# A change to a kernel

A Trainium2 kernel in raw Bass. Each change is traced through the code before it is run; then its result is given, and at the end why.

## The inputs

From the reference program:

~~~python
kernel_name = 'mk_flamingo_gated_d2_seqx_r8_1b9f37'
~~~

The reference program's inputs, by name, type and shape:

~~~text
x: float32 [16, 128, 256]
ctx_1024: float32 [16, 128, 128]
mask_BxS2_bf1: bool [16, 128]
g_xattn: float32 [2]
g_ffn: float32 [2]
L0_xattn_Wq: float32 [256, 2048]
L0_xattn_Wk: float32 [128, 2048]
L0_xattn_Wv: float32 [128, 2048]
L0_xattn_Wo: float32 [2048, 256]
L0_xattn_gq: float32 [128]
L0_xattn_gk: float32 [128]
L0_ffn_gate_W_packed: int32 [2048, 128]
L0_ffn_gate_scales: float32 [2048, 8]
L0_ffn_up_W_packed: int32 [2048, 128]
L0_ffn_up_scales: float32 [2048, 8]
L0_ffn_down_W_packed: int32 [256, 1024]
L0_ffn_down_scales: float32 [256, 64]
L1_xattn_Wq: float32 [256, 2048]
L1_xattn_Wk: float32 [128, 1024]
L1_xattn_Wv: float32 [128, 1024]
L1_xattn_Wo: float32 [2048, 256]
L1_ffn_W_router: float32 [8, 256]
L1_ffn_W_sgate: float32 [1, 256]
L1_ffn_Ws_gate_up: float32 [256, 1408]
L1_ffn_Ws_down: float32 [704, 256]
L1_ffn_We_gate_up: float32 [8, 256, 352]
L1_ffn_We_down: float32 [8, 176, 256]
~~~

## The kernel

This version passes the check below. Parts that the changes do not touch are left out, as marked.

~~~python
from contextlib import ExitStack
import concourse.bass as bass
from concourse import mybir
F32 = mybir.dt.float32
F32R = mybir.dt.float32r
I32 = mybir.dt.int32
U8 = mybir.dt.uint8
F8 = mybir.dt.float8e3
ALU = mybir.AluOpType
ACT = mybir.ActivationFunctionType
AX = mybir.AxisListType
P = 128
B = 16
D = 256
KD = D // P
H = 16
GB = 4
G = B // GB
N = GB * P
QH = 4
NQ = H // QH
EPS = 1e-5
MASKED = -float(2 ** 100)
SKV = 8
I_SH, I_MOE, E = 704, 176, 8
NF0 = 2048
def f32(ap):
    return ap.bitcast(F32)
class Core:
    def __init__(self, nc, ctx):
        self.nc, self.ctx = nc, ctx
        self.x = self.sb("x_sb", [P, B, D])
        self.ident = self.sb("ident", [P, P])
        self.gates = self.sb("gates", [P, 4])
        self.half = self.sb("half", [P, 16])
        self.bn, self.mv, self.rstd = self.sb("bn", [P, GB, 6]), self.sb("mv", [P, 7, GB]), self.sb("rstd", [P, GB])
        self.bank = [ctx.enter_context(nc.psum_tensor(f"bank{i}", [P, N], F32)) for i in range(8)]
        self.sems = []
        self.x_loaded = self.sem("x_loaded_first"), self.sem("x_loaded_rest")
    def sem(self, name):
        self.sems.append(self.nc.alloc_semaphore(name))
        return self.sems[-1]
    def recycle_semaphores(self, kept):
        self.nc.clear_and_free_semaphores([s for s in self.sems if s not in kept])
        self.sems = list(kept)
        self.nc.all_engine_barrier()
    def sb(self, name, shape, dt=F32):
        return self.ctx.enter_context(self.nc.sbuf_tensor(name, shape, dt))
    def two_views(self, name, shape, ctx):
        offset = (self.nc.sbuf_base + 31) // 32 * 32
        rounded = ctx.enter_context(self.nc.sbuf_tensor(f"{name}_lo", shape, F32R))
        return self.nc.alloc_sbuf_tensor_at(f"{name}_raw", shape, F32, offset=offset), rounded
def three_pass(nc, out, w, x, start, stop):
    nc.tensor.matmul(out, w[0], x[0], start=start, stop=False)
    nc.tensor.matmul(out, w[0], x[1], start=False, stop=False)
    return nc.tensor.matmul(out, w[1], x[0], start=False, stop=stop)
class TokenNorm:
    def __init__(self, nc, core, name, tiles=None):
        self.nc, self.core = nc, core
        self.bn, self.mv, self.rstd = tiles or (core.bn, core.mv, core.rstd)
        self.stats_ready, self.halves_ready, self.moments_ready, self.rstd_ready = self.sems = [
            core.sem(f"{n}_{name}") for n in ("stats_ready", "halves_ready", "moments_ready", "rstd_ready")]
# ... lines 63 to 77 left out
    def root(self, pool, m):
        pool.wait_ge(self.moments_ready, m + 1)
        self.nc.gpsimd.tensor_tensor(self.rstd[:, :], self.mv[:, 1, :], self.core.half[:, 0:GB], ALU.pow).then_inc(self.rstd_ready, 1)
    def normalise(self, dve, m, xn, ready):
        dve.wait_ge(self.rstd_ready, m + 1)
        for b in range(GB):
            last = self.nc.vector.tensor_scalar(xn[:, b, :], flat(self.core.x[:, bass.ds(m * GB + b, 1), :]), self.mv[:, 0, b:b + 1],
                                                self.rstd[:, b:b + 1], ALU.subtract, ALU.mult)
        last.then_inc(ready, 1)
def credit(name):
    return {"k_summed": 2, "pc_ready": 1, "out_read": 1}.get(name, 0)
def flat(ap):
    return ap.rearrange("p a b -> p (a b)")
class EarlyWeights:
    def __init__(self, nc, core, offset, a):
        def at(name, shape, first):
            return nc.alloc_sbuf_tensor_at(name, shape, F32, offset=offset + 4 * first)
        self.v, self.k, self.o = at("v_early", [P, SKV * P], 0), at("k_early", [P, SKV * P], SKV * P), at("o_early", [P, H, D], 2 * SKV * P)
        self.ctx = at("ctx_early", [P, B, P], 2 * SKV * P + H * D)
        self.loaded = {n: core.sem(f"{n}_early_loaded") for n in "vkoc"}
        self.a = a
    def load(self, sp):
        a = self.a
        sp.dma_start(self.v[:, :], a["L1_xattn_Wv"]).then_inc(self.loaded["v"], 16)
        sp.dma_start(self.k[:, :], a["L1_xattn_Wk"]).then_inc(self.loaded["k"], 16)
        sp.dma_start(self.ctx[:, :, :], a["ctx_1024"].rearrange("b s c -> s b c")).then_inc(self.loaded["c"], 16)
        sp.dma_start(self.o[:, :, :], a["L1_xattn_Wo"].rearrange("(h d) e -> d h e", d=P)).then_inc(self.loaded["o"], 16)
def prepare_attention(nc, core, layer, Wq, Wk, Wv, Wo, w, a, early, norm):
# ... lines 106 to 110 left out
    with ExitStack() as ctx:
        def sb(name, shape, dt=F32):
            return ctx.enter_context(nc.sbuf_tensor(f"{name}_p{layer}", shape, dt))
        def sem(name):
            return core.sem(f"{name}_p{layer}")
# ... lines 116 to 139 left out
        def is_product(n):
            return units[n][0] in ("vo", "m")
        def before(n):
            return sum(is_product(k) == is_product(n) for k in range(n))
        with nc.Block() as block:
# ... lines 145 to 167 left out
                def _(pool):
                    nc.gpsimd.memset(core.ident[:, :], 0.0).then_inc(zeroed, 1)
                    nc.gpsimd.memset(core.half[:, :], -0.5).then_inc(made, 1)
                    pool.wait_ge(zeroed, 1)
                    nc.gpsimd.affine_select(out=core.ident[:, :], in_=core.ident[:, :], compare_op=ALU.not_equal,
                                            fill=1.0, base=0, pattern=[[-1, P]], channel_multiplier=1).then_inc(ident_made, 1)
                    pool.wait_ge(made, 1)
                    pool.wait_ge(raw_hi, 2)
                    nc.gpsimd.tensor_tensor(w["q"][1][:, 1, :], q_raw[:, 1, :], f32(w["q"][0][:, 1, :]), ALU.subtract)
            else:
                @block.gpsimd
                def _(pool):
                    norm.root(pool, 0)
# ... lines 181 to 219 left out
            def target(kind, i, part):
                if kind == "vo":
                    return flat(w["vo"][part][:, 2 * i:2 * i + 2, :])
                return w["q"][part].rearrange("p k (h c) -> p h k c", c=P)[:, 2 * i:2 * i + 2, :, :]
            def bank_view(n, kind):
                return core.bank[n % 8][:, :].rearrange("p (h k c) -> p h k c", h=2, k=KD) if kind == "m" else core.bank[n % 8][:, :]
            @block.scalar
            def _(act):
# ... lines 228 to 230 left out
                for n, (kind, i) in enumerate(units):
                    if layer == 0 and units[n] in as_loaded:
                        k = as_loaded.index(units[n])
                        act.wait_ge(loaded_q[k], 16)
                        nc.scalar.activation(w["q"][0][:, k, :], q_raw[:, k, :], ACT.Copy).then_inc(raw_hi, 1)
# ... lines 236 to 250 left out
            def _(dve):
# ... lines 252 to 265 left out
                for n, (kind, i) in enumerate(units):
                    if not is_product(n):
                        continue
                    if layer == 0 and units[n] == as_loaded[0]:
                        dve.wait_ge(raw_hi, 1)
                        nc.vector.tensor_tensor(w["q"][1][:, 0, :], q_raw[:, 0, :], f32(w["q"][0][:, 0, :]), ALU.subtract)
# ... lines 272 to 274 left out
                if layer == 0:
                    dve.wait_ge(raw_hi, KD + 1)
                    nc.vector.tensor_tensor(w["k"][1][:, :], k_raw[:, :], f32(w["k"][0][:, :]), ALU.subtract)
def quad_order(layer, j):
    text = """
        K0 S1 Kc0 X0 EX0 Sm1 W0 R0 Kq0 K1 K2 W1 Rp0 K3 EX1 Kc1 Kq1 Kc2 Kr0 Kc3 X1 T0 R1 Th0 Kq2 S2 Kr1 Tl0 Kq3
        Q0 C0 Rp1 T1 Q1 Kr2 S3 Qv0 Kr3 Sm2 Ch0 KN0 QT0 Cl0 Th1 Qv1 KH0 Qq0 W2 EX2 Sm3 QTc0 Tl1 Q2 R2 Qr0 EX3 C1
        Rp2 Qq1 QT1 Qv2 Q3 Ch1 R3 Qr1 T2 QTc1 Cl1 Qv3 Qq2 Qr2 KT0 Th2 KH1 Tl2 CT0 KTc0 W3 KH2 KT1 Rp3 QT2 C2 Qq3
        KH3 LNA0 KTc1 E0 QTc2 Ch2 E1 T3 KT2 Th3 KTc2 KT3 KTc3 Qp0 Qp1 Qp2 Cl2 QT3 Tl3 QTc3 LNB0 C3 Qr3 Ch3
        CT1 Cl3 Qp3 CN0 S4 Sm4""" if layer == 0 else """
        X0 X1 NX0 NX1 EX0 S1 Sm1 Q0 R0 Rp0 Qc0 EX1 W0 LNA0 NA0 RQ0 Q1 R1 Rp1 W1 T0 S2 Th0 Tl0 RT0 RQ1 W2 C0 T1 W3 S3 Sm2 Qc1 EX2 R2 Rp2
        Th1 Tl1 Ch0 Cl0 RK0 RL0 C1 Sm3 E0 T2 E1 Ch1 Cl1 Th2 Tl2 PL0 EX3 Q2 Q3 R3 Rp3 SC0 SC1 Qc2 LNB0 NB0 RS0 Qc3 C2 Ch2 Cl2 T3 Th3 Tl3
        S4 Sm4 C3 SC2 SC3 Ch3 Cl3 CN0"""
    only = {"LNA": 2, "LNB": 2, "X": 3, "CT": 2, "CN": NQ - 1, "E": NQ, "NA": 1, "NB": 1, "NX": 2, "RT": 2, "RL": 2, "RS": 2,
            "RQ": 3, "RK": 3, "PL": 3, "SC": 3}
    order = []
    for word in text.split():
        name, i = word.rstrip("01234"), int(word[-1])
        if only.get(name, j) == j:
            order.append((name, i % GB, j + i // GB))
    return order
ROUTE = ("SR", "NA", "NB", "NX", "RT", "RL", "RS", "RQ", "RK", "PL", "SC")
NEXT = ("LNA", "LNB", "X", "CT", "CN")
PROJ = ("K", "Kc", "Kq", "Kr", "KN", "KH", "KT", "KTc", "Q", "Qc", "Qv", "Qq", "Qr", "Qp", "QT", "QTc")
RING = ("X", "CT", "K", "Q", "KT", "QT", "SR", "NX", "RT", "RK", "XF")
DRAINED = {"Kc": "K", "Qc": "Q", "Qv": "Q", "KTc": "KT", "QTc": "QT", "RL": "RT", "PL": "RK"}
def orders_of(layer):
    def each(j, *names):
        return [(name, i, j) for i in range(4) for name in names]
    pre = NQ - 1
    start = [("LNA", 0, pre)] if layer == 0 else []
    start += [("LNB", 0, pre)]
    if layer == 0:
        start += [("CT", 0, pre), ("CT", 1, pre)] + [("K", 0, pre), ("Kc", 0, pre), ("K", 1, pre), ("Kc", 1, pre), ("Kq", 0, pre), ("Kr", 0, pre), ("K", 2, pre), ("Kc", 2, pre),
                                                    ("Kq", 1, pre), ("Kr", 1, pre), ("K", 3, pre), ("Kc", 3, pre)] + [(n, i, pre) for i in (2, 3) for n in ("Kq", "Kr")]
    start += [("X", 0, pre), ("X", 1, pre)]
    if layer == 0:
        start += [("KN", 0, pre)] + each(pre, "KH") + [("Q", 0, pre), ("Qv", 0, pre)]
        for i in range(4):
            start += [("Q", i + 1, pre)] * (i < 3) + [("Qq", i, pre), ("QT", i, pre), ("QTc", i, pre), ("Qr", i, pre), ("Qp", i, pre)]
            start += [("Qv", i + 1, pre)] * (i < 3)
        start += each(pre, "KT", "KTc")
    else:
        start += each(pre, "Q", "Qc") + [("SR", 0, pre)]
    start += [("S", 0, NQ), ("Sm", 0, NQ), ("CN", 0, pre)]
    start += [s for s in quad_order(layer, NQ) if s[0] not in ("W", "E") and s[0] not in ROUTE]
    body = [s for j in range(1, NQ + 1) for s in quad_order(layer, j)]
    last = [s for j in range(1, NQ) for s in quad_order(layer, j)
            if s[0] not in NEXT and not (j == NQ - 1 and s[0] in PROJ) and s[2] < NQ]
    if layer == 1:
        for i, behind in ((0, ("Tl", 2, NQ - 1)), (1, ("Cl", 2, NQ - 1))):
            last.insert(last.index(behind) + 1, ("SH", i, NQ))
    if layer == 0:
        last += [("LNF", 0, NQ)] + each(NQ, "W")
    else:
        last += [("SH", 2, NQ), ("W", 0, NQ), ("XF", 0, NQ), ("SH", 3, NQ), ("W", 1, NQ), ("XF", 1, NQ), ("W", 2, NQ), ("SH", 4, NQ), ("W", 3, NQ), ("SH", 5, NQ)]
    last += [("E", 0, NQ), ("E", 1, NQ)]
    return {"start": start, "plain": [s for s in body if s[0] not in ROUTE], "body": body, "last": last}
def attention(nc, core, layer, w, a, gate_up, norm, norm_after, packed, router):
    L = layer
    ctx_dram = a["ctx_1024"]
    with ExitStack() as ctx:
        def sb(name, shape, dt=F32):
            return ctx.enter_context(nc.sbuf_tensor(f"{name}_a{L}", shape, dt))
        def pair(name, shape):
            return [sb(f"{name}_{p}", shape, F32R) for p in ("hi", "lo")]
        sems = {}
        def sem(name):
            if name not in sems:
                sems[name] = core.sem(f"{name}_a{L}")
            return sems[name]
        q = sb("q", [P, 2, QH, N])
        probs = sb("probs", [P, 2, QH, P])
        pt = pair("pt", [P, QH * P])
        pc = pair("pc", [P, 2, GB, QH, P])
        xt = w["xt"] if L == 1 else pair("xt", [P, KD, N])
        cn = pair("cn", [P, GB, P])
        ctx_raw = sb("ctx_raw", [P, GB, P])
# ... lines 353 to 372 left out
        root = float(P) ** -0.5
        def out_of(b):
            return out_bank[b // 2][:, b % 2 * D:(b % 2 + 1) * D]
        def quads(g, j):
            return g * NQ + j
        def nth(per, m, i):
            return m * per + (i + 1)
        def round_of(name, g, j):
            if name in PROJ:
                return quads(g, j + 1)
            if name in NEXT:
                return g + 1
            if name in ROUTE:
                return max(g - 1, 0)
            if name == "E":
                return g
            return quads(g, j)
        per = {"X": 2, "CT": 2, "K": 4, "Q": 4, "KT": 4, "QT": 4, "NX": 2, "SR": 1, "RT": 1, "RK": 1, "XF": 2}
        filled = {n: sem(f"{n.lower()}_filled") for n in per if n not in ROUTE and n != "XF"}
        released = {"X": sem("x_split"), "CT": sem("ct_split"), "K": sem("k_copied"), "KT": sem("kt_copied"),
                    "Q": sem("q_tok_copied" if L == 0 else "q_copied"), "QT": sem("q_copied")}
        orders = orders_of(L)
        rings = {}
        for part, order in orders.items():
# ... lines 397 to 416 left out
        with nc.Block() as block:
            @block.sync
            def _(sp):
                def load(g):
                    src = ctx_dram[bass.ds(g * GB, GB)].rearrange("b s c -> s b c")
                    sp.dma_start(ctx_raw[:, :, :], src).then_inc(sem("ctx_loaded"), 16)
# ... lines 423 to 425 left out
                with sp.Fori(1, G) as g:
                    sp.wait_ge(sem("cn_ready"), g)
                    load(g)
                sp.wait_ge(filled["Q"], 4 * G * NQ)
                if L == 0:
                    packed.load(sp)
# ... lines 432 to 434 left out
            def _(pe):
                def bank_free(part, g, step):
                    ring, slots = rings[part]
                    at = ring.index(step)
                    if at < 2 and part == "start":
                        return proj_bank[slots[step]]
                    before, gb = (ring, g) if at >= 2 else (rings["body"][0], g - 1)
                    n, i, j = before[at - 2]
                    pe.wait_ge(released[n], nth(per[n], round_of(n, gb, j), i))
                    return proj_bank[slots[step]]
                def step(part, g, name, i, j):
# ... lines 446 to 464 left out
                    elif name == "K":
                        if i % 2 == 0:
                            pe.wait_ge(sem("ct_split"), nth(2, g + (j + 1) // NQ, i // 2))
                        t = (j + 1) % NQ
                        cols = slice(t * QH * P, (t + 1) * QH * P)
                        last = three_pass(nc, bank[:, :], [c[:, i, :] for c in ct], [k[:, cols] for k in w["k"]], True, True)
                    elif name == "Q":
                        if i == 0:
                            pe.wait_ge(sem("x_split"), nth(2, g + (j + 1) // NQ, 1))
                        h = (j + 1) % NQ * QH + i
                        cols = slice((j + 1) % NQ * QH * P, ((j + 1) % NQ + 1) * QH * P)
                        for k in range(KD if L == 0 else 0):
                            last = three_pass(nc, bank[:, :], [a[:, k, i * P:(i + 1) * P] for a in xt], [a[:, k, cols] for a in w["q"]],
                                              k == 0, k == KD - 1)
                        for k in range(KD if L == 1 else 0):
                            last = three_pass(nc, bank[:, :], [a[:, k, h * P:(h + 1) * P] for a in w["q"]], [a[:, k, :] for a in xt],
                                              k == 0, k == KD - 1)
                    elif name == "KT":
# ... lines 483 to 489 left out
                    elif name == "S":
# ... lines 491 to 495 left out
                        if L == 1:
                            batch = (g + j // NQ) * GB + i
                            bias = w["bias"][:, bass.ds(batch * P, P)].unsqueeze(1).to_broadcast([P, QH, P])
                            nc.tensor.matmul(bank[:, :], w["bias_row"][:, :], bias, start=True, stop=False)
                            keys = w["ctx_t"][:, bass.ds(batch * P, P)]
                        for h in range(QH):
                            last = nc.tensor.matmul(bank[:, h * P:(h + 1) * P], q[:, j % 2, h, i * P:(i + 1) * P],
                                                    kt[:, i, h * P:(h + 1) * P] if L == 0 else keys, start=L == 0, stop=L == 0 or h == QH - 1)
                        last.then_inc(sem("s_filled"), 1)
                        return
# ... lines 506 to 509 left out
                        last.then_inc(sem("t_filled"), 1)
                        return
                    elif name == "C":
                        if i == 0 and j == NQ:
                            pe.wait_ge(sem("cn_ready"), g + 2)
                        pe.wait_ge(sem("pt_ready"), nth(4, m, i))
                        pe.wait_ge(sem("pc_ready"), m * 4 + i + credit("pc_ready"))
                        last = three_pass(nc, c_bank[:, :], [a[:, i, :] for a in cn], [a[:, :] for a in pt], True, True)
                        last.then_inc(sem("c_filled"), 1)
                        return
                    elif name == "W":
                        if i == 0:
                            pe.wait_ge(sem("pc_ready"), nth(4, m - 1, GB - 1) + credit("pc_ready"))
                        if i == 0 and j == 1:
                            pe.wait_ge(sem("out_read"), 2 * g + credit("out_read"))
                        hh = (j - 1) * QH + i
                        for b in range(GB):
                            last = three_pass(nc, out_of(b), [a[:, (j - 1) % 2, b, i, :] for a in pc], [a[:, hh, :] for a in w["vo"]],
                                              hh == 0 and b % 2 == 0, hh == H - 1 and b % 2 == 1)
                        last.then_inc(sem("w_done"), 1)
                        return
                    else:
                        return
                    last.then_inc(filled[name], 1)
                step.engine = pe
                walk(step)
            @block.scalar
            def _(act):
                def step(part, g, name, i, j):
                    m = round_of(name, g, j)
                    fill = DRAINED.get(name, name)
                    bank = proj_bank[rings[part][1][(fill, i, j)]] if (fill, i, j) in rings[part][1] else None
                    if name in ROUTE:
                        router.scalar_step(act, name, m, i, bank)
                    elif name == "XF":
                        gate_up.tokens_hi(act, 0, i, bank)
                    elif name == "SH":
                        act.wait_ge(sem("s_filled"), 4 * G * NQ)
                        gate_up.weights_hi(act, i)
                    if name in ("X", "CT", "KTc", "Qc", "QTc"):
                        act.wait_ge(filled[fill], nth(per[fill], m, i))
                    if name == "X":
                        nc.scalar.activation(xt[0][:, i, :], bank[:, :], ACT.Copy).then_inc(sem("x_hi_ready"), 1)
# ... lines 553 to 564 left out
                    elif name == "Kq":
                        act.wait_ge(sem("k_summed"), nth(4, m, i) - 2 + credit("k_summed"))
                        act.wait_ge(sem("k_copied"), nth(4, m, i))
                        nc.scalar.activation(k_sq[:, i % 2, :], k_raw[:, i, :], ACT.Square).then_inc(sem("k_squared"), 1)
# ... lines 569 to 578 left out
                    elif name == "Ch":
                        act.wait_ge(sem("c_filled"), nth(4, m, i))
                        nc.scalar.activation(flat(pc[0][:, j % 2, i, :, :]), c_bank[:, :], ACT.Copy).then_inc(sem("pc_hi_ready"), 1)
                    elif name == "CN":
                        if L == 0:
# ... lines 584 to 592 left out
            def _(dve):
                def step(part, g, name, i, j):
# ... lines 595 to 628 left out
                    elif name == "KN":
                        dve.wait_ge(sem("k_summed"), nth(4, m, GB - 1) + credit("k_summed"))
                        nc.vector.tensor_scalar(k_ss[:, :], k_ss[:, :], P * EPS, None, ALU.add).then_inc(sem("k_ss_ready"), 1)
                    elif name == "Qr":
# ... lines 633 to 637 left out
                    elif name == "Sm":
                        dve.wait_ge(sem("s_filled"), nth(4, m, i))
                        nc.vector.tensor_reduce(nmax[:, i % 2, :], s_bank[i % 2][:, :].rearrange("p (h s) -> p h s", s=P), AX.X, ALU.max,
                                                negate=True).then_inc(sem("max_ready"), 1)
                        if L == 0 and i == 0:
                            dve.wait_ge(sem("q_norm_ready"), nth(4, m, QH - 1))
                        dve.wait_ge(sem("max_ready"), nth(4, m, i))
# ... lines 645 to 648 left out
                        last.then_inc(sem("bias_ready"), 1)
                    elif name == "R":
                        dve.wait_ge(sem("exp_done"), nth(4, m, i))
                        nc.vector.reciprocal(rden[:, i % 2, :], den[:, i % 2, :]).then_inc(sem("rden_ready"), 1)
                    elif name == "Tl":
                        dve.wait_ge(sem("pt_hi_ready"), nth(4, m, i))
                        nc.vector.tensor_tensor(pt[1][:, :], t_bank[:, :], f32(pt[0][:, :]), ALU.subtract).then_inc(sem("pt_ready"), 1)
                    elif name == "Cl":
                        dve.wait_ge(sem("pc_hi_ready"), nth(4, m, i))
                        hi, lo = (flat(c[:, j % 2, i, :, :]) for c in pc)
                        nc.vector.tensor_tensor(lo, c_bank[:, :], f32(hi), ALU.subtract).then_inc(sem("pc_ready"), 1)
                    elif name == "CN":
                        if L == 1:
                            dve.wait_ge(sem("ctx_loaded"), m * 16 + 16)
                            mask = w["mask_col"][:, bass.ds(m * GB, GB)].unsqueeze(2).to_broadcast([P, GB, P])
                            nc.vector.tensor_tensor(cm[:, :, :], ctx_raw[:, :, :], mask, ALU.mult).then_inc(sem("ctx_masked"), 1)
                        dve.wait_ge(sem("cn_hi_ready"), m + 1)
                        src = ctx_raw if L == 0 else cm
                        nc.vector.tensor_tensor(flat(cn[1][:, :, :]), flat(src[:, :, :]), f32(flat(cn[0][:, :, :])),
                                                ALU.subtract).then_inc(sem("cn_ready"), 1)
                    elif name == "E":
                        dve.wait_ge(sem("w_done"), g * H + H)
                        here = flat(core.x[:, bass.ds(g * GB + 2 * i, 2), :])
                        nc.vector.scalar_tensor_tensor(out=here, in0=out_bank[i][:, :], scalar=core.gates[:, L:L + 1], in1=here,
                                                       op0=ALU.mult, op1=ALU.add).then_inc(sem("out_read"), 1)
                for first in ["pc_ready", "out_read"] + (["k_summed"] if L == 0 else []):
                    dve.sem_inc(sem(first), credit(first))
                step.engine = dve
                walk(step)
            @block.gpsimd
            def _(pool):
                def step(part, g, name, i, j):
                    m = round_of(name, g, j)
                    if name in ROUTE:
                        router.gpsimd_step(pool, name, m, i, None)
                    elif name == "LNF":
                        norm_after.root(pool, 0)
                    elif name == "LNA":
                        norm.root(pool, m)
                    elif name == "Rp":
                        pool.wait_ge(sem("rden_ready"), nth(4, m, i))
                        scale = rden[:, i % 2, :].unsqueeze(2).to_broadcast([P, QH, P])
                        nc.gpsimd.tensor_tensor(probs[:, i % 2, :, :], probs[:, i % 2, :, :], scale, ALU.mult).then_inc(sem("probs_scaled"), 1)
# ... lines 692 to 705 left out
def flamingo(nc, a, out):
    with ExitStack() as whole:
# ... lines 708 to 710 left out
        for layer in range(2):
# ... lines 712 to 715 left out
            else:
                whole.enter_context(nc.sbuf_tensor("router_space", [P, ROUTER_SPACE // 4], F32))
                router = Router(nc, core, a, shared_space)
            home = (nc.sbuf_base + 31) // 32 * 32
            with ExitStack() as ctx:
                def pair(name, shape):
                    return [ctx.enter_context(nc.sbuf_tensor(f"{name}_{p}{layer}", shape, F32R)) for p in ("hi", "lo")]
                def sb(name, shape, dt=F32):
                    return ctx.enter_context(nc.sbuf_tensor(f"{name}{layer}", shape, dt))
                if layer == 0:
                    w = {"q": pair("wq", [P, KD, H * P]), "vo": pair("wvo", [P, H, D])}
                    w["k"] = pair("wk", [P, H * P])
                    w["gain"] = sb("gain", [P, 1])
                else:
                    w = {"vo": pair("wvo", [P, H, D])}
                    gate_up = SharedFront(nc, core, router)
                    w["q"], w["xt"] = pair("wq", [P, KD, H * P]), pair("xt_a", [P, KD, N])
# ... lines 733 to 748 left out
class PackedWeights:
    BLOCK = 32
    CODE_BITS = 0xB8 - 256 << 24
    W = 3 * P
    def __init__(self, nc, core, a, offset):
        self.nc, self.a = nc, a
        def at(name, shape, dt=F32):
            tile = nc.alloc_sbuf_tensor_at(f"{name}_dq", shape, dt, offset=self.end)
            self.end += 4 * int(shape[1] if len(shape) == 2 else shape[1] * shape[2] * shape[3])
            return tile
        self.end = offset
        self.words = at("words", [P, NF0 // P, 3, P], I32)
        self.scale_raw = at("scale_raw", [P, 3 * P])
        self.scale = at("scale", [P, NF0 // P, 3, 8])
        self.loaded = core.sem("packed_loaded")
    def load(self, sp):
        a = self.a
        def rows(v):
            return v.rearrange("(t p) c -> p t c", p=P)
        for m, name in enumerate(("gate", "up")):
            sp.dma_start(self.words[:, :, m, :], rows(a[f"L0_ffn_{name}_W_packed"])).then_inc(self.loaded, 16)
            sp.dma_start(self.scale_raw[:, m * P:(m + 1) * P].rearrange("p (t c) -> p t c", c=8), rows(a[f"L0_ffn_{name}_scales"])).then_inc(self.loaded, 16)
        for e in range(KD):
            sp.dma_start(self.words[:, :, 2, e * (P // 2):(e + 1) * (P // 2)],
                         a["L0_ffn_down_W_packed"][e * P:(e + 1) * P].rearrange("p (t c) -> p t c", c=P // 2)).then_inc(self.loaded, 16)
        sp.dma_start(self.scale_raw[:, 2 * P:3 * P].rearrange("p (e c) -> p e c", e=KD),
                     a["L0_ffn_down_scales"].rearrange("(e p) c -> p e c", p=P)).then_inc(self.loaded, 16)
    LOADS = 7
# ... lines 777 to 780 left out
        def at(name, shape, *kinds):
            tiles = [nc.alloc_sbuf_tensor_at(f"{name}_{view}", shape, dt, offset=self.end) for view, dt in kinds]
            self.end += 4 * shape[1] * shape[2]
            return tiles
# ... lines 785 to 792 left out
    def load(self, dma, a):
        dma.dma_start(self.ws_raw[:, :, :], a["L1_ffn_Ws_gate_up"].rearrange("(k c) n -> c k n", c=P)).then_inc(self.loaded, 16)
        for k in range(KD):
            dma.dma_start(self.we_raw[:, k, :].rearrange("p (e n) -> p e n", e=E),
                          a["L1_ffn_We_gate_up"][:, k * P:(k + 1) * P, :].rearrange("e c n -> c e n")).then_inc(self.loaded, 16)
    def columns(self, i):
        return [slice(half * I_SH + i * P, half * I_SH + min((i + 1) * P, I_SH)) for half in range(2)]
    def xt_of(self, part, k, m):
        return self.xt[part][:, m, k * N:(k + 1) * N]
    def transpose_tokens(self, m, k, bank):
        for b in range(GB):
            last = self.nc.tensor.transpose(bank[:, b * P:(b + 1) * P], self.router.pay[:, m * GB + b, k * P:(k + 1) * P], self.core.ident[:, :])
        last.then_inc(self.filled, 1)
    def tokens_hi(self, act, m, k, bank):
        act.wait_ge(self.filled, 2 * m + k + 1)
        self.nc.scalar.activation(self.xt_of(0, k, m), bank[:, :], ACT.Copy).then_inc(self.x_hi_ready, 1)
    def tokens_lo(self, dve, m, k, bank):
        dve.wait_ge(self.x_hi_ready, 2 * m + k + 1)
        self.nc.vector.tensor_tensor(self.xt_of(1, k, m), bank[:, :], f32(self.xt_of(0, k, m)), ALU.subtract).then_inc(self.released, 1)
    def weights_hi(self, act, i):
        if i == 0:
            act.wait_ge(self.loaded, 16 * 3)
        for cols in self.columns(i):
            self.nc.scalar.activation(self.ws[0][:, :, cols], self.ws_raw[:, :, cols], ACT.Copy).then_inc(self.ws_hi, 1)
    def weights_lo(self, dve, i):
        for half, cols in enumerate(self.columns(i)):
            dve.wait_ge(self.ws_hi, 2 * i + half + 1)
            last = self.nc.vector.tensor_tensor(self.ws[1][:, :, cols], self.ws_raw[:, :, cols], f32(self.ws[0][:, :, cols]), ALU.subtract)
        last.then_inc(self.ws_split, 1)
def feed_forward(nc, core, early, norm, packed):
    NT = NF0 // P
    LAG = 2
    with ExitStack() as ctx:
        def sb(name, shape, dt=F32):
            return ctx.enter_context(nc.sbuf_tensor(f"{name}_f0", shape, dt))
        def pair(name, shape):
            return [sb(f"{name}_{p}", shape, F32R) for p in ("hi", "lo")]
        sems = {}
        def sem(name):
            if name not in sems:
                sems[name] = core.sem(f"{name}_f0")
            return sems[name]
# ... lines 835 to 839 left out
        def xt_of(part, k, m):
            return xt[part][:, bass.ds((m * KD + k) * N, N)]
# ... lines 842 to 848 left out
        out_bank, misc, g_bank, u_bank = core.bank[0:2], core.bank[2:4], core.bank[4:6], core.bank[6:8]
        def out_of(b):
            return out_bank[b // 2][:, b % 2 * D:(b % 2 + 1) * D]
        ahead = {3: ["LNA 0"], 5: ["LNB 0"], 7: ["X 0", "X 1"]}
        late = {10: ["LNA 0"], 12: ["LNB 0"], 14: ["X 0", "X 1"]}
        def steps(*words, groups=0):
            return [(word.split()[0], int(word.split()[1]), groups) for word in words]
        def dequantised(i):
            return steps(*([f"CO {i + 4}"] if i + 4 < NT else []), *([f"VA {i + 3}"] if i + 3 < NT else []),
                         *([f"DG {i + 2}", f"DD {i + 2}"] if i + 2 < NT else []))
        def group_order(finish, prepare):
            rest = ["FLUSH 0"] + [f"D {i}" for i in range(NT - LAG, NT)]
            order = []
            for i in range(NT):
                order += steps(f"GU {i}") + (steps(*rest, groups=-1) if finish and i == 0 else [])
                order += steps("E 1", groups=-1) if finish and i == 1 else []
                order += steps(f"A {i}")
                order += steps("E 0", groups=-1) if finish and i == 0 else []
                order += [] if finish else dequantised(i)
                order += steps(f"D {i - LAG}") if i >= LAG else []
                order += steps(*(ahead if finish else late).get(i, []), groups=1) if prepare else []
            return order + (steps(*rest, "E 0", "E 1") if not prepare else [])
# ... lines 871 to 876 left out
        for part, order in orders.items():
# ... lines 878 to 881 left out
        def nth(n, m, i):
            return m * n + (i + 1)
        def walk(emit):
            for s in orders["start"]:
                emit("start", 0, *s)
            with emit.engine.Fori(1, G - 1) as g:
                for s in orders["body"]:
                    emit("body", g, *s)
            for s in orders["last"]:
                emit("last", G - 1, *s)
        def wait_past(engine, semaphore, count):
            if not isinstance(count, int) or count > 0:
                engine.wait_ge(semaphore, count)
        with nc.Block() as block:
            @block.sync
            def _(sp):
                sp.wait_ge(sem("value_ready"), 2 * NT)
                early.load(sp)
            @block.tensor
            def _(pe):
                def bank_free(part, g, step):
                    ring, slots = rings[part]
                    k = ring.index(step)
                    if k >= 2 or part != "start":
                        before, gb = (ring, g) if k >= 2 else (rings["body"][0], g - 1)
                        n, i, groups = before[k - 2]
                        pe.wait_ge(released[n], nth(per[n], gb + groups, i))
                    return misc[slots[step]]
# ... lines 910 to 955 left out
                def split_hi(m, i):
                    act.wait_ge(sem("up_read"), m * NT + i + 1)
                    nc.scalar.activation(hs[0][:, i % (LAG + 1), :], hid[:, i % 2, :], ACT.Copy).then_inc(sem("h_hi_ready"), 1)
# ... lines 959 to 982 left out
                def split_lo(m, i):
                    dve.wait_ge(sem("h_hi_ready"), m * NT + i + 1)
                    s = i % (LAG + 1)
                    nc.vector.tensor_tensor(hs[1][:, s, :], hid[:, i % 2, :], f32(hs[0][:, s, :]), ALU.subtract).then_inc(sem("h_ready"), 1)
# ... lines 987 to 1058 left out
REGION = 17 * P
TILES = (2 * B * P + E * (P - 1)) // P
PAY = D + 2
SLOTS = 6
EI = I_MOE // 2
TOGETHER = 3
NF = E + 1
ROUTER_SPACE = 33792
class Router:
    def __init__(self, nc, core, a, offset):
        self.nc, self.core, self.a, self.end = nc, core, a, offset
        def at(name, shape, dt=F32):
            size = 4
            for n in shape[1:]:
                size *= n
            tile = nc.alloc_sbuf_tensor_at(f"{name}_r", shape, dt, offset=self.end)
            self.end += (size + 31) // 32 * 32
            return tile
        def sem(name):
            return core.sem(f"{name}_r")
        self.pay_space = offset
        self.pay = at("pay", [P, B, PAY])
        self.before, self.ones = at("before", [P, P], F32R), at("ones", [P, P], F32R)
# ... lines 1082 to 1099 left out
        self.rows_in = nc.dram_tensor("rows_in", (E * REGION, PAY), F32, kind="Internal").ap()
# ... lines 1101 to 1107 left out
    def load(self, sp):
        sp.dma_start(self.raw[0:1, :], self.a["L1_ffn_W_sgate"]).then_inc(self.loaded, 16)
        sp.dma_start(self.raw[1:NF, :], self.a["L1_ffn_W_router"]).then_inc(self.loaded, 16)
    def tensor_step(self, pe, name, m, i, bank):
# ... lines 1112 to 1121 left out
        elif name == "RT":
            if m == 0:
                pe.wait_ge(self.released["SR"], 1)
            pe.wait_ge(self.released["NX"], 2 * m + 2)
            for b in range(GB):
                for k in range(KD):
# ... lines 1128 to 1142 left out
    def scalar_step(self, act, name, m, i, bank):
# ... lines 1144 to 1147 left out
        elif name == "NX":
            act.wait_ge(self.filled["NX"], 2 * m + i + 1)
            if m and i == 0:
                act.wait_ge(self.filled["RT"], m)
            nc.scalar.activation(self.tokens[:, i, :], bank[:, :], ACT.Copy).then_inc(self.released["NX"], 1)
        elif name == "RL":
            act.wait_ge(self.shifted_ready, m + 1)
            nc.scalar.activation(flat(self.expd[:, :, :]), flat(self.shifted[:, :, :]), ACT.Exp).then_inc(self.exp_ready, 1)
    def chained(self, dve, ins):
        self.steps += 1
        ins.then_inc(self.router_step, 1)
        dve.wait_ge(self.router_step, self.steps)
    def vector_step(self, dve, name, m, i, bank):
# ... lines 1161 to 1168 left out
        elif name == "RL":
            dve.wait_ge(self.filled["RT"], m + 1)
            nc.vector.tensor_copy(logit[:, :, :], bank[:, 0:64].rearrange("p (b r) -> p b r", r=16)[:, :, 0:NF]).then_inc(self.released["RT"], 1)
            dve.wait_ge(self.released["RT"], m + 1)
            self.chained(dve, nc.vector.tensor_reduce(self.lmax[:, :], logit[:, :, 1:NF], AX.X, ALU.max))
            nc.vector.tensor_scalar(shifted[:, :, 0:1], logit[:, :, 0:1], -1.0, None, ALU.mult)
# ... lines 1175 to 1183 left out
        elif name == "RQ":
# ... lines 1185 to 1193 left out
            else:
                self.chained(dve, nc.vector.tensor_tensor(above[:, :, :, :], above[:, :, :, :], ties[:, :, :, :], ALU.add))
                self.chained(dve, nc.vector.tensor_reduce(rank[:, :, :], above[:, :, :, :], AX.X, ALU.add))
                if m:
                    dve.wait_ge(self.filled["RK"], m)
                nc.vector.tensor_scalar(self.member[:, :], flat(rank[:, :, :]), 2.0, None, ALU.is_lt).then_inc(self.member_ready, 1)
                nc.vector.tensor_scalar(chosen[:, 0, :, :], rank[:, :, :], 0.0, None, ALU.is_equal)
                self.chained(dve, nc.vector.tensor_scalar(chosen[:, 1, :, :], rank[:, :, :], 1.0, None, ALU.is_equal))
        elif name == "PL":
            if m == 0:
                dve.wait_ge(self.counted, 6)
            dve.wait_ge(self.filled["RK"], m + 1)
            placed = bank[:, 0:GB * E].rearrange("p (b e) -> p b e", e=E)
            nc.vector.tensor_tensor(facts[:, 0, :, :], placed, self.base[:, m:m + 1, :].to_broadcast([P, GB, E]), ALU.add)
            nc.vector.tensor_tensor(self.base[:, m + 1, :], self.base[:, m, :], bank[:, 64:64 + E], ALU.add).then_inc(self.released["RK"], 1)
            dve.wait_ge(self.released["RK"], m + 1)
            prod = self.prod
            self.chained(dve, nc.vector.tensor_tensor(prod[:, :, :, :], chosen[:, :, :, :].rearrange("p r b e -> p r (b e)").unsqueeze(2).to_broadcast([P, 2, 3, GB * E]),
# ... lines 1212 to 1217 left out
    def scatter(self, row, where, out, done):
        self.nc.gpsimd.indirect_dma_start(out, bass.IndirectOffsetOnAxis(where, 0), row, None).then_inc(done, 16)
    def gpsimd_step(self, pool, name, m, i, bank):
        nc, before, tri, base = self.nc, self.before, self.tri, self.base
# ... lines 1222 to 1235 left out
        elif name == "NA":
            self.norm.root(pool, m)
        elif name == "SC":
            b = m * GB + i
            pool.wait_ge(self.places_ready, m + 1)
            for r in range(2):
                self.scatter(self.pay[:, b, :], self.row_of[:, r, b:b + 1], self.rows_in[:, :], self.rows_sent)
def routed_feed_forward(nc, core, a, out_dram, gate_up, router, home):
    sems = {}
    def sem(name):
        if name not in sems:
            sems[name] = core.sem(f"{name}_f1")
        return sems[name]
    def at(name, offset, shape, dt=F32):
        return nc.alloc_sbuf_tensor_at(f"{name}_f1", shape, dt, offset=offset)
# ... lines 1251 to 1256 left out
    free = [gate_up.end]
    def behind(name, shape, dt=F32):
        size = 4
        for n in shape[1:]:
            size *= n
        free[0] += size
        return at(name, free[0] - size, shape, dt)
    we = [we_hi, we_lo]
    de_space = free[0]
    de_raw, de_lo = behind("de_raw", [P, 2, E, D]), at("de_lo", de_space, [P, 2, E, D], F32R)
    de = [behind("de_hi", [P, 2, E, D], F32R), de_lo]
    hs = [behind(f"hs_{n}", [P, 3, N], F32R) for n in ("hi", "lo")]
    act_space = free[0]
    act_g = behind("act_g", [P, 2, N])
    assert free[0] <= nc.sbuf_usable_end
    ds = [at("ds_hi", router.end, [P, SLOTS, D], F32R), ds_lo]
    expert_f, first, local, expert_i, row_i = [at(n, router.scratch + 160 * k, [P, 40], t) for k, (n, t) in enumerate(
        (("expert_f", F32), ("first", F32), ("local", F32), ("expert_i", I32), ("row_i", I32)))]
    past, pad_rows = at("past", router.scratch + 800, [P, 40, E]), at("pad_rows", router.scratch + 2080, [P, PAY])
    number, spill, goal, dest, base = router.number, router.spill, router.goal, router.dest, router.base
    lo_space = xt_space + 4 * G * KD * N
    xs_raw, y_sb = at("xs_raw", xt_space, [P, 3, PAY]), at("y_sb", xt_space + 4 * KD * N, [P, 3, D])
    e_act, e_hid = at("e_act", act_space, [P, 2, I_MOE]), at("e_hid", act_space + 2 * 4 * I_MOE, [P, 2, I_MOE])
    xs = [at(f"xs_{n}", lo_space + 2048 * k, [P, 2, KD * P], F32R) for k, n in enumerate(("hi", "lo"))]
    ht = [at(f"ht_{n}", lo_space + 4096 + 2048 * k, [P, 2, 2 * P], F32R) for k, n in enumerate(("hi", "lo"))]
    de_flat = [v[:, :, :, :].rearrange("p c e d -> p c (e d)") for v in de]
    y_tok = [at(f"y_tok{k}", space, [P, 2, GB, 2 * D]) for k, space in enumerate((router.pay_space, home))]
    y_tok = [y_tok[m // 2][:, m % 2, :, :] for m in range(G)]
    rows_out = nc.dram_tensor("rows_out", (2 * B * P + TILES * P, D), F32, kind="Internal").ap()
    by_token = rows_out[0:2 * B * P].rearrange("(b s r) d -> s b (r d)", s=P, r=2)
    out_bank, misc, g_bank, u_bank = core.bank[0:2], core.bank[2:4], core.bank[4:6], core.bank[6:8]
    AHEAD = 13
    LAST = G - 1
    def width(i):
        return min(P, I_SH - i * P)
    def out_of(b):
        return out_bank[b // 2][:, b % 2 * D:(b % 2 + 1) * D]
    extras = {
        0: ["NB 3", "SE 0", "SE 1"],
        1: ["NX 3 0", "NX 3 1", "SD 0", "SE 2", "SE 3"],
        2: ["RT 3", "SD 1", "SE 4", "SE 5"],
        3: ["RL 3", "SD 2", "SE 6", "SE 7"],
        4: ["RS 3", "RQ 3 0", "SD 3", "SD 4", "SX 0"],
        5: ["X 1 0", "X 1 1", "RQ 3 1", "SD 5", "SX 1", "SX 2"],
        6: ["RK 3", "SX 3", "SX 4"],
        7: ["PL 3", "SC 3 0", "SC 3 1", "SC 3 2", "SC 3 3"],
        8: ["TB 0", "SX 5"],
        9: ["X 2 0", "X 2 1", "SX 6"],
        10: ["X 3 0", "X 3 1", "SX 7"],
        16: ["CB 0 0"], 17: ["CB 0 1"], 18: ["CB 1 0"], 19: ["CB 1 1"], 20: ["CB 2 0"], 21: ["CB 2 1"], 22: ["CB 3 0"], 23: ["CB 3 1"],
    }
    def steps(*words):
        return [(w.split()[0], *(int(n) for n in w.split()[1:])) for w in words]
    def finish(m):
        return steps(f"FL {m}", f"D {m} 4", f"D {m} 5")
    def slot(s):
        m, i = divmod(s, SLOTS)
        out = steps(f"GU {s}")
        if i == 0 and s:
            out += finish(m - 1)
        if m and i == 1:
            out += steps(f"E {m - 1} 1")
        out += steps(f"A {s}")
        if i == 0 and s:
            out += steps(f"E {m - 1} 0")
        if i >= 2:
            out += steps(f"D {m} {i - 2}")
        return out + steps(*extras.get(s, []))
    order = steps("NA 3")
    for s in range(AHEAD):
# ... lines 1327 to 1337 left out
    filled = {"X": gate_up.filled, "XT": sem("xt_filled"), **router.filled}
    released = {"X": gate_up.released, "XT": sem("xt_released"), **router.released}
    ring = [s for s in order if s[0] in filled]
    def count(step):
        name, arg = step[0], step[1:]
        if name in ("X", "NX"):
            return 2 * arg[0] + arg[1] + 1
        return arg[0] + 1
    def bank_of(step):
        return misc[ring.index(step) % 2]
    def routing_bank(step):
        fill = {"RL": ("RT", *step[1:]), "PL": ("RK", *step[1:])}.get(step[0], step)
        return bank_of(fill) if fill in ring else None
    def routing(step):
        return step[0], step[1], step[2] if len(step) > 2 else 0, routing_bank(step)
    with nc.Block() as block:
# ... lines 1354 to 1391 left out
            def ring_bank(step):
                k = ring.index(step)
                if k >= 2:
                    old = ring[k - 2]
                    pe.wait_ge(released[old[0]], count(old))
                return misc[k % 2]
# ... lines 1398 to 1482 left out
            def split_hi(s):
                r = width(s % SLOTS)
                act.wait_ge(sem("up_freed"), s + 1)
                nc.scalar.activation(hs[0][0:r, s % 3, :], hid[0:r, s % 2, :], ACT.Copy).then_inc(sem("h_hi_ready"), 1)
# ... lines 1487 to 1543 left out
            def split_lo(s):
                r = width(s % SLOTS)
                dve.wait_ge(sem("h_hi_ready"), s + 1)
                nc.vector.tensor_tensor(hs[1][0:r, s % 3, :], hid[0:r, s % 2, :], f32(hs[0][0:r, s % 3, :]), ALU.subtract).then_inc(sem("h_ready"), 1)
            def chained(ins):
                router.chained(dve, ins)
# ... lines 1550 to 1644 left out
        def _(pool):
            for step in order:
# ... lines 1647 to 1658 left out
                elif name == "TB":
                    pool.wait_ge(router.filled["RT"], G)
                    nc.gpsimd.memset(pad_rows[:, :], 0.0).then_inc(sem("pads_made"), 1)
                    pool.wait_ge(sem("pads_made"), 1)
# ... lines 1663 to 1672 left out
_INS = ["x", "ctx_1024", "mask_BxS2_bf1", "g_xattn", "g_ffn",
# ... lines 1674 to 1677 left out
def kernel(**inputs):
# ... lines 1679 to 1683 left out
    for name in _INS:
# ... lines 1685 to 1688 left out
        aps[name] = nc.dram_tensor(f"in_{name}", v.shape, mybir.dt.from_np(v.dtype), kind="ExternalInput").ap()
    out = nc.dram_tensor("out", (B, P, D), F32, kind="ExternalOutput").ap()
# ... lines 1691 to 1694 left out
~~~

## The check

Each version is built for the chip and then run in the instruction-level simulator with its race detector on. The run must end, and the outputs must be finite and agree with the reference within bounds. A version can fail by a data race, a semaphore race, a deadlock, NaN or inf, wrong values, a read of memory that it has not written, or a refusal by the build. The simulator fills memory that was never written with NaN and refuses most reads of bytes that still belong to an earlier tile. The race detector takes semaphore waits and drains, with what follows from them, as order. Queue order serves between TensorE's matmuls and transposes, except in the row-tile case below; on another engine it does not order a compute instruction's write after an earlier compute instruction's read, whatever the distance. It also counts as data races, when nothing orders them, two engines on one PSUM bank and 32-partition quadrant, reads included; two matmuls from different row tiles of one tiling mode into one bank and quadrant; and two Pool instructions in which different Q7 cores both read or both write the same 16 partitions, the cores being counted from each operand's start partition. A wait on an engine's compute instruction covers its earlier compute instructions. Most reads of SBUF or PSUM bytes last written under another tensor's name are refused, padding included.

## Change 1, to the kernel above

~~~diff
--- before.py
+++ after.py
@@ -293,6 +293,12 @@
         if only.get(name, j) == j:
             order.append((name, i % GB, j + i // GB))
     return order
+def final_quad():
+    text = """
+        EX0 S1 Sm1 R0 Rp0 EX1 W0 RQ0 R1 Rp1 T0 S2 Th0 Tl0 RQ1 W1 C0 Sm2 T1 S3 Ch0 Cl0 EX2 R2 Rp2 Th1 Tl1 RK0 W2 C1 Sm3 T2
+        Ch1 Cl1 EX3 Th2 Tl2 R3 Rp3 PL0 SC0 SC1 W3 C2 T3 Ch2 Cl2 SH0 Th3 Tl3 WB0 SH1 C3 WB1 XF0 Ch3 Cl3 SH2 WB2 XF1 SC2 SC3
+        SH3 WB3 E0 SH4 SH5 E1"""
+    return [(word[:-1], int(word[-1]), NQ if word[:-1] in ("SH", "XF", "WB", "E") else NQ - 1) for word in text.split()]
 ROUTE = ("SR", "NA", "NB", "NX", "RT", "RL", "RS", "RQ", "RK", "PL", "SC")
 NEXT = ("LNA", "LNB", "X", "CT", "CN")
 PROJ = ("K", "Kc", "Kq", "Kr", "KN", "KH", "KT", "KTc", "Q", "Qc", "Qv", "Qq", "Qr", "Qp", "QT", "QTc")
@@ -319,16 +325,9 @@
     start += [("S", 0, NQ), ("Sm", 0, NQ), ("CN", 0, pre)]
     start += [s for s in quad_order(layer, NQ) if s[0] not in ("W", "E") and s[0] not in ROUTE]
     body = [s for j in range(1, NQ + 1) for s in quad_order(layer, j)]
-    last = [s for j in range(1, NQ) for s in quad_order(layer, j)
+    last = [s for j in range(1, NQ if layer == 0 else NQ - 1) for s in quad_order(layer, j)
             if s[0] not in NEXT and not (j == NQ - 1 and s[0] in PROJ) and s[2] < NQ]
-    if layer == 1:
-        for i, behind in ((0, ("Tl", 2, NQ - 1)), (1, ("Cl", 2, NQ - 1))):
-            last.insert(last.index(behind) + 1, ("SH", i, NQ))
-    if layer == 0:
-        last += [("LNF", 0, NQ)] + each(NQ, "W")
-    else:
-        last += [("SH", 2, NQ), ("W", 0, NQ), ("XF", 0, NQ), ("SH", 3, NQ), ("W", 1, NQ), ("XF", 1, NQ), ("W", 2, NQ), ("SH", 4, NQ), ("W", 3, NQ), ("SH", 5, NQ)]
-    last += [("E", 0, NQ), ("E", 1, NQ)]
+    last += [("LNF", 0, NQ)] + each(NQ, "W") + [("E", 0, NQ), ("E", 1, NQ)] if layer == 0 else final_quad()
     return {"start": start, "plain": [s for s in body if s[0] not in ROUTE], "body": body, "last": last}
 def attention(nc, core, layer, w, a, gate_up, norm, norm_after, packed, router):
     L = layer
@@ -528,6 +527,13 @@
                                               hh == 0 and b % 2 == 0, hh == H - 1 and b % 2 == 1)
                         last.then_inc(sem("w_done"), 1)
                         return
+                    elif name == "WB":
+                        pe.wait_ge(sem("pc_ready"), nth(4, m - 1, i) + credit("pc_ready"))
+                        for h in range(QH):
+                            last = three_pass(nc, out_of(i), [a[:, (j - 1) % 2, i, h, :] for a in pc], [a[:, H - QH + h, :] for a in w["vo"]],
+                                              False, h == QH - 1 and i % 2 == 1)
+                        last.then_inc(sem("w_done"), 1)
+                        return
                     else:
                         return
                     last.then_inc(filled[name], 1)
@@ -667,7 +673,7 @@
                         nc.vector.tensor_tensor(flat(cn[1][:, :, :]), flat(src[:, :, :]), f32(flat(cn[0][:, :, :])),
                                                 ALU.subtract).then_inc(sem("cn_ready"), 1)
                     elif name == "E":
-                        dve.wait_ge(sem("w_done"), g * H + H)
+                        dve.wait_ge(sem("w_done"), g * H + (H if L == 0 or part != "last" else H - QH + 2 * i + 2))
                         here = flat(core.x[:, bass.ds(g * GB + 2 * i, 2), :])
                         nc.vector.scalar_tensor_tensor(out=here, in0=out_bank[i][:, :], scalar=core.gates[:, L:L + 1], in1=here,
                                                        op0=ALU.mult, op1=ALU.add).then_inc(sem("out_read"), 1)
@@ -1292,17 +1298,19 @@
     def out_of(b):
         return out_bank[b // 2][:, b % 2 * D:(b % 2 + 1) * D]
     extras = {
-        0: ["NB 3", "SE 0", "SE 1"],
-        1: ["NX 3 0", "NX 3 1", "SD 0", "SE 2", "SE 3"],
-        2: ["RT 3", "SD 1", "SE 4", "SE 5"],
-        3: ["RL 3", "SD 2", "SE 6", "SE 7"],
-        4: ["RS 3", "RQ 3 0", "SD 3", "SD 4", "SX 0"],
-        5: ["X 1 0", "X 1 1", "RQ 3 1", "SD 5", "SX 1", "SX 2"],
-        6: ["RK 3", "SX 3", "SX 4"],
-        7: ["PL 3", "SC 3 0", "SC 3 1", "SC 3 2", "SC 3 3"],
-        8: ["TB 0", "SX 5"],
-        9: ["X 2 0", "X 2 1", "SX 6"],
-        10: ["X 3 0", "X 3 1", "SX 7"],
+        0: ["NB 3", "SD 0", "SD 1", "SE 0", "SE 1"],
+        1: ["NX 3 0", "NX 3 1", "SD 2", "SD 3", "SD 4", "SD 5", "SE 2"],
+        2: ["X 1 0", "X 1 1", "RT 3", "SE 3"],
+        3: ["RL 3"],
+        4: ["RS 3", "RQ 3 0", "SE 4", "SE 5"],
+        5: ["RQ 3 1", "SE 6", "SE 7"],
+        6: ["RK 3", "SX 0", "SX 1"],
+        7: ["PL 3", "SC 3 0", "SC 3 1", "SC 3 2", "SC 3 3", "SX 2"],
+        8: ["TB 0", "SX 3"],
+        9: ["X 2 0", "X 2 1", "SX 4"],
+        10: ["X 3 0", "X 3 1", "SX 5"],
+        11: ["SX 6"],
+        12: ["SX 7"],
         16: ["CB 0 0"], 17: ["CB 0 1"], 18: ["CB 1 0"], 19: ["CB 1 1"], 20: ["CB 2 0"], 21: ["CB 2 1"], 22: ["CB 3 0"], 23: ["CB 3 1"],
     }
     def steps(*words):
~~~

### Trace

1. Hunks in order.
 - `final_quad()` is new: a fixed list for layer 1's last quad, with j = 4 for `SH`, `XF`, `WB`, `E` and j = 3 otherwise.
 - `orders_of`: for layer 1 `last` takes quads 1 and 2 from `quad_order`, then `final_quad()`. Layer 0 keeps its list.
 - PE gets `WB`: a batch's last four heads into `out_of(i)`, reading `pc` and `vo`, with semaphores `pc_ready` and `w_done`.
 - DVE `E`: the `w_done` threshold is split per half in layer 1's last part.
 - `extras`: `SD` moves earlier, `SE` and `SX` later, `X 1` earlier; keys 11 and 12 are added.

2. Is the new list complete? The old j=3 quad, filtered by `only`, `NEXT`, `PROJ` and `s[2] < NQ`, gives EX0-3, S1-3, Sm1-3, R0-3, Rp0-3, W0-3, T0-3, Th/Tl0-3, C0-3, Ch/Cl0-3, RQ0, RQ1, RK0, PL0, SC0-3. The new string has each of these once. S0 and Sm0 of j=3 come from `S4 Sm4` of quad 2, which passes `s[2] < NQ` as 3 < 4. NX, RT, RL, RS belong to quad 2 and NA, NB to quad 1. SH0-5, XF0-1 and E0-1 are present, and WB0-3 replace W0-3 of j=4. `word[:-1]` parses every word, since all indices are one digit.

3. `WB` counts. `round_of("WB", 3, 4)` falls through to quads = 16, so m-1 = 15. The wait is `nth(4, 15, i) + 1` = 62+i. `Cl` of quad 15, batch i, takes `pc_ready` to 61+i plus the credit 1 = 62+i. So `WB` i waits for exactly its own batch. The slot is `(4-1)%2` = 1, and quad 3's `Ch`/`Cl` write `j % 2` = 1. Heads are `H - QH + h` = 12..15, the same as hh for j=4. Operands keep the shapes of `W`: K=128, free 256, one half bank.

4. Accumulation. Does `start=False` for every `WB` lose or keep the sum? The bank's bits are cleared only at `hh == 0 and b % 2 == 0` and set by the group's matmuls; W0-3 of j=1..3 have run before. TensorE order holds, so `WB` adds. `stop` falls on WB1 and WB3, the last matmul of each bank.

5. `E` counts. With g=3, 48 increments precede the group, 12 W add up to 60, and WB0..WB3 give 61..64. E0 waits 48+12+2 = 62, that is WB1; E1 waits 64, that is WB3. E0 then reads `out_bank[0]` while PE may run WB2 or WB3, which write batches 2 and 3 in `out_bank[1]`. Different banks, so no collision. In the body the value remains g*16+16. That `walk` passes "last" is unprinted, but `bank_free` compares the same `part` with "start" and `rings` is keyed by it.

6. Queues of the last quad.
 PE: S1 W0 T0 S2 W1 C0 T1 S3 RK0 W2 C1 T2 W3 C2 T3 WB0 C3 WB1 XF0 WB2 XF1 WB3.
 ACT: EX0 EX1 Th0 Ch0 EX2 Th1 Ch1 EX3 Th2 Ch2 SH0 Th3 SH1 XF0 Ch3 SH2 XF1 SH3-5.
 DVE: Sm1 R0 RQ0 R1 Tl0 RQ1 Sm2 Cl0 R2 Tl1 Sm3 Cl1 Tl2 R3 PL0 Cl2 SH0 Tl3 SH1 XF0 Cl3 SH2 XF1 SH3 E0 SH4 SH5 E1.
 Pool: Rp0 Rp1 Rp2 Rp3 SC0-3.

7. Does any wait point forward? Ch0 now precedes EX2: it needs C0, which needs Tl0 and the previous quad's Cl3. EX2 needs Sm2, ahead of Cl0 on DVE. R2 sits behind Cl0, which needs only Ch0, ahead of EX2. T2 needs Rp2, R2, EX2: all reachable. Ch1 before EX3 needs C1, which needs Tl1 and Cl0. Th2 behind EX3 needs Sm3, ahead of Tl2. T3 needs Rp3, R3, EX3. Tl3 sits behind SH0, whose hi half needs `loaded` 48 and `s_filled` 64; S3 is issued already, and the old order met SH0 earlier still, before EX3, so the load cannot depend on anything later. C3 needs Tl3 and Cl2. Ch3 sits behind ACT's XF0, whose transposes follow WB1 (needs Cl1). WB3 needs Cl3. No cycle.

8. Ordering that may have been carried by neighbours, since some wait lines of T, Th, S and EX are left out. T1, T2, T3 still follow C0, C1, C2, whose `pt_ready` waits cover the previous `Tl` read of `t_bank`. S2 follows T0 and S3 follows T1, as before. EX2 and EX3 follow Th0 and Th1 on ACT, so the T0/T1 reads of `probs` are behind them. Sm2 and Sm3 follow R0 and R1, whose `exp_done` waits cover the bias reads. Th1 used to precede Ch0, and now has Ch0's `c_filled` wait ahead of it: stronger.

9. `pc` WAR. Quad 3's Ch0 writes slot 1, last read by quad 2's W steps. Its `c_filled` wait is on C0, after those on PE, and a wait covers earlier instructions. W3 of j=3 was delayed, but it reads slot 0, which nobody rewrites in this part.

10. Projection ring. Quad 3's ring steps were RK0, XF0, XF1 and still are, so slots are unchanged. XF0 waits for the fill two before (Q3 of quad 2), XF1 for RK0's release by PL0. PL0 is ahead of XF0 on DVE. The key `("XF", i, 4)` matches.

11. Could XF0 overwrite something still live, now that it runs before Ch3/Cl3? The address of `gate_up.xt` is not printed. The old XF0 came after W0 of j=4, when `q`, `probs`, `pt`, `cn` were dead while `pc` slot 1 and `vo` were still read by W1-3. The new one is behind C3, so the same tiles are dead: T3, S3 and C3 have completed. Newly live are only `c_bank` and the not yet finished `pc` slot 1, which had to stay intact before as well. Its source `router.pay[:, 0:4]` was filled in earlier groups.

12. SC2 and SC3 move only in the listing; Pool order stays Rp3, SC0..SC3.

13. FFN ring, new, ahead of the expert steps: NX30 NX31 X10 X11 RT3 RK3 X20 X21 X30 X31. X10 waits NX30's release and X11 NX31's. RT3 waits `gate_up.released` 3, given by `tokens_lo` of X10 (2 from XF, plus 1), ahead of RL3 on DVE. RK3 waits for 4, X20 for RL's release. `routing_bank` takes its parity from the same `ring`. X1 is ready well before GU 6.

14. SD, SE, SX. Each index still appears once: SD0-5, SE0-7, SX0-7. Slots 11 and 12 lie under `AHEAD` = 13, so `slot(s)` emits them before the expert steps. D 0 0 comes at slot 2, after SD0. Could the earlier SD or X1 clobber bytes? `de` and `hs` lie behind `gate_up.end`, `ds_hi` at `router.end`. The addresses of `ds_lo` and `we_hi`, the raw loads' waits and the step bodies are left out. In `SharedFront` `at` advances `self.end` after each tile, so tiles made by separate calls do not overlap, and X1 does not land on `we_raw` if it is one of them. Nothing printed shows a conflict.

15. Space, dtypes and tiles are unchanged. The riskiest new access is E0's read of `out_bank[0]` while WB2/WB3 are outstanding; the threshold 62 with `out_of(i)` on bank i//2 closes it. The remaining doubt is an unseen dependence of the moved SD, SE or X1 steps. The forecast is a pass.

Verdict before the run: it passes the check (chance of passing: 83 in 100).

### Result

The version passed the check.

## Why change 1 passed

A near version deadlocked:

~~~text
DeadlockException: Deadlock detected!
simulate(): machine quiescent with 33 timeline(s) still parked — deadlock:
  core 0 I-11347: parked on SemWait { wait: SyncWait { sync_type: semaphore, id: 181, ant_name: Some("table_ready_f1"), wait_mode: sem_ge_imm, wait_value: Some(1), wait_reg: None }, receive_overhead_ns: 0 }
  core 0 I-11807: parked on SemWait { wait: SyncWait { sync_type: semaphore, id: 120, ant_name: Some("rt_released_r"), wait_mode: sem_ge_imm, wait_value: Some(4), wait_reg: None }, receive_overhead_ns: 29 }
[cut]
~~~

From that version to this one:

~~~diff
--- before.py
+++ after.py
@@ -1301,5 +1301,5 @@
         0: ["NB 3", "SD 0", "SD 1", "SE 0", "SE 1"],
         1: ["NX 3 0", "NX 3 1", "SD 2", "SD 3", "SD 4", "SD 5", "SE 2"],
-        2: ["RT 3", "X 1 0", "X 1 1", "SE 3"],
+        2: ["X 1 0", "X 1 1", "RT 3", "SE 3"],
         3: ["RL 3"],
         4: ["RS 3", "RQ 3 0", "SE 4", "SE 5"],
~~~

The order could most easily have broken where the change moves `X 1 0` and `X 1 1` up to slot 2, ahead of `RL 3` in slot 3. `ring_bank` makes each fill wait for the release of the fill two before it. In this version the ring starts NX30, NX31, X10, X11, RT3, RK3. X11 therefore waits for NX31's release, and RT3 for X10's, at 2·1+0+1 = 3. Both are given before `RL 3`.

The near version had NX30, NX31, RT3, X10, X11. X11 then had to wait for RT3's release at count 3+1 = 4. That is the message's `rt_released_r` with `wait_value: Some(4)`. Only `RL 3` gives it, through `then_inc(self.released["RT"], 1)` on VectorE. VectorE likely sat in `tokens_lo` of X11, waiting for `x_hi_ready`, which needs ACT's `tokens_hi`, which needs PE's X11: a cycle. The park on `table_ready_f1` is likely downstream. The kernel before the change had the same ring order, but X11 stood in slot 5, after `RL 3`.

The rule comes from the code: `pe.wait_ge(released[old[0]], count(old))` must not name a release that VectorE emits behind the fill's own drain.

On a chip. No chip run of this version is shown, and a pass in the simulator leaves that open.

The trace in hindsight. The forecast was right. Step 13 decided it: it lists the new ring, gives X11 the wait on NX31's release, RT3 the count 3 and RK3 the count 4, and finds `tokens_lo` of X10 ahead of RL3. Step 15 names E0's read of `out_bank[0]` as the riskiest access. Its threshold 48+12+2 = 62 holds, but the near version broke at the ring of step 13. Steps 8, 11 and 14 rest partly on left-out wait lines, addresses and step bodies, and the emission of slots 11 and 12 on a loop body that is left out. The pass settles in the simulator the doubts about the moved SD, SE and X1 steps.

To carry over. When fills of a two-bank ring are reordered in a shared step list, recompute for each fill which release its wait names, and check that the draining engine emits that release before the drain of the waiting fill.
